# A change to a kernel

A Trainium2 kernel in raw Bass for eight cores. Each change is traced through the code before it is run; then its result is given, and at the end why.

## The inputs

From the reference program:

~~~python
kernel_name = 'mk_vit_tower_d1_tok_img2048_r4_9c4b92'
~~~

The reference program's inputs, by name, type and shape, before any split over the cores:

~~~text
x: float32 [16, 192, 64, 2]
L0_tok_log_dt: float32 [192]
L0_tok_B_ri: float32 [192, 64, 2]
L0_tok_inv_A_real: float32 [192, 64]
L0_tok_A_imag: float32 [192, 64]
L0_attn_qk_w: float32 [512, 512]
L0_attn_vg_w: float32 [1024, 512]
L0_attn_o_w: float32 [512, 512]
L0_attn_a_w: float32 [16, 512]
L0_attn_b_w: float32 [16, 512]
L0_attn_b_bias: float32 [16]
L0_attn_beta_bias: float32 [16]
L0_attn_A_log: float32 [16]
L0_attn_dt_bias: float32 [16]
L0_attn_q_conv_w: float32 [256, 1, 4]
L0_attn_k_conv_w: float32 [256, 1, 4]
L0_attn_v_conv_w: float32 [512, 1, 4]
L0_ffn_gate_up_packed: int32 [2816, 64]
L0_ffn_gate_up_scales: float16 [4, 2816]
L0_ffn_down_packed: int32 [512, 176]
L0_ffn_down_scales: float16 [11, 512]
~~~

## The kernel

This version passes the check below. Parts that the changes do not touch are left out, as marked.

~~~python
import math
from contextlib import ExitStack
import concourse.bass as bass
from concourse import mybir
F32 = mybir.dt.float32
F16 = mybir.dt.float16
F8 = mybir.dt.float8e4
I32 = mybir.dt.int32
ALU = mybir.AluOpType
ACT = mybir.ActivationFunctionType
X = mybir.AxisListType.X
CORES = 8
P = 128
B = 2
T = 192
C = 512
N = 64
H, DK, DV = 16, 16, 32
TC = P // B
NCH = T // TC
SUB = 16
NS = TC // SUB
HH, H8 = 2, 8
U = B * HH
KC = C // P
TAPS = 4
HIST = TAPS - 1
NM = 8
FF = 1408
KF = FF // P
DOWN_FIRST = 6
FG = 2 * FF
NA, NB = 16, 32
HT = T // 2
TP = 16
PC = TC // (2 * TP)
R_POWERS = ((1, 2), (2, 4), (3, 8), (4, 16))
L_POWERS = ((5, 1), (6, 2), (7, 4), (8, 8))
DVE_LEFTS = (1,)
SAMPLES = U * NS
PAIR, COLS = 2 * SUB, 3 * 2 * SUB
# ... lines 42 to 54 left out
UP_PIECES = 4
UPW = FG // UP_PIECES
# ... lines 57 to 71 left out
UP_HALF = UPW // 2
# ... lines 73 to 75 left out
def program(nc, ins, out):
    ctx = ExitStack()
    def sb(name, shape, dt=F32):
        return ctx.enter_context(nc.sbuf_tensor(name, shape, dt))
    def sem(name):
        return ctx.enter_context(nc.semaphore(name))
    def dram(name, shape):
        return nc.dram_tensor(name, shape, F32, kind="Internal").ap()
    with ctx:
        names = {"ident": P, "pairs": 2, "by_head": SPAN, "by_row": 4 * SPAN, "lower": 2 * SUB * SUB, "taps": NM * TAPS, "pair_bias": 3}
        consts = sb("consts", [P, sum(names.values())])
        ident, pairs, by_head, by_row, lower, taps, pair_bias = (
# ... lines 88 to 90 left out
        taps = taps.rearrange("p (m q) -> p m q", q=TAPS)
# ... lines 92 to 94 left out
        wab = sb("wab", [P, KC, 2 * H])
        wgu, wdn = sb("wgu", [P, KC, FG]), sb("wdn", [P, KF, C])
        work = sb("work", [P, KF * P + 4 * P + KC * P])
        hid = work[:, 0:KF * P].rearrange("p (m r) -> p m r", r=P)
        sg = work[:, KF * P:(KF + 4) * P].rearrange("p (k n) -> p k n", k=2)
# ... lines 100 to 107 stand in the diff
        stat = sb("stat", [P, NCH, 2, 16])
        cb, cv = sb("cb", [P, NM, B, HIST + TC]), sb("cv", [P, NM, P])
        ee, yy = sb("ee", [P, C]), sb("yy", [P, C])
        gate = sb("gate", [P, KC, P])
        arena = sb("arena", [P, SAMPLES * COLS + SAMPLES * 2 * PAIR])
# ... lines 113 to 116 left out
        vt, vsb = sb("vt", [P, SAMPLES, DV]), sb("vsb", [P, 2, SAMPLES, DV])
# ... lines 118 to 122 left out
        gp = sb("gp", [P, 2, 2 * SUB])
        dec = sb("dec", [P, SUB, SUB])
        am, tm = sb("am", [P, 17 * SUB]), sb("tm", [P, 17 * SUB])
# ... lines 126 to 129 left out
        state, carry, rr = sb("state", [P, U, DV]), sb("carry", [P, 3, U, DV]), sb("rr", [P, U, DV])
        osb, norms = sb("osb", [P, SAMPLES, DV]), sb("norms", [P, 3, SAMPLES])
        of = x2T
# ... lines 133 to 137 left out
        def cut(q):
            k = q % 2
            if q < UP_PIECES:
                width, nib = UPW, flat[:, 3 * UPW + k * UPW:3 * UPW + (k + 1) * UPW]
# ... lines 142 to 148 stand in the diff
        ps = ctx.enter_context(nc.psum_tensor("ps", [P, 8, 512], F32))
        hd = dram("h_scratch", (NCH, TC, NA, B, NB))
        kkd = dram("kk_scratch", (NCH, SAMPLES, H8 // 2, SUB, 2, PAIR))
        pzd = dram("pz_scratch", (NCH, P, SUB, PZ))
        block = ctx.enter_context(nc.Block())
        def sems(prefix, names):
            return [sem(prefix + n) for n in names.split()]
# ... lines 156 to 164 stand in the diff
        v_sb = sem("v_sb")
        p_z, p_e, p_one, p_ln, p_dif, p_dec, p_mask, p_pz, p_out, p_in = sems("p_", "z e one ln dif dec mask pz out in")
        r_sol, r_key, r_z, r_zp, r_ks, r_r, r_zk, r_s, r_o = sems("r_", "sol key z zp ks r zk s o")
        o_sq, o_on, o_g, o_att, o_res = sems("o_", "sq on g att res")
        f_xn, f_xTp, f_xT, f_gu, f_sg, f_hid, f_y, f_sy, f_res, f_out = sems("f_", "xn xTp xT gu sg hid y sy res out")
# ... lines 170 to 201 left out
        def dve_order(rights, lefts, codes, normalise, take, decays, growth, spans, masks, flip, invert, start, resid, renew, output, gated, attend, hidden, down):
# ... lines 203 to 215 left out
            spans(0)
            masks(0)
            take(0, 1)
            rights(4)
            invert(0)
            codes(6)
            codes(2)
            resid(0, 0)
            start(0)
            normalise(1)
            rights(5)
            renew(0, 0)
            resid(0, 1)
            renew(0, 1)
            resid(0, 2)
            renew(0, 2)
            resid(0, 3)
# ... lines 233 to 301 left out
        def pool_order(lefts, codes):
# ... lines 303 to 309 left out
            lefts(4)
            lefts(5)
            codes(2)
# ... lines 313 to 321 stand in the diff
            fetch(0)
            normalise(0)
# ... lines 324 to 330 stand in the diff
            take(0, 1)
            decays(0)
            growth(0)
            half(2)
            sums(0)
# ... lines 336 to 345 stand in the diff
            start(0, 0)
            start(0, 1)
            half(4)
# ... lines 349 to 355 stand in the diff
            take(1, 1)
            act_qk(1)
            growth(1)
            expand(1)
            opened(1)
# ... lines 361 to 409 left out
            down(1)
            hidden(2, 0)
            hidden(2, 1)
            hidden(2, 2)
            hidden(2, 3)
# ... lines 415 to 428 stand in the diff
            opened(0)
            gram(0)
            tok(3)
            start(0, 0)
            start(0, 1)
            tok(4)
            normalise(1)
            parts(0, 0)
            keys(0, 1)
            parts(0, 1)
            ab(1)
            keys(0, 2)
            parts(0, 2)
            keys(0, 3)
            parts(0, 3)
# ... lines 444 to 508 left out
        def counted(order, names):
            before, passed = {}, dict.fromkeys(names, 0)
            def noting(name):
                def piece(*at_):
                    before[(name, *at_)] = dict(passed)
                    passed[name] += 1
                return piece
# ... lines 516 to 523 stand in the diff
            if q < UP_PIECES:
                sides = lambda a: a.rearrange("p (a n) -> p a n", a=2)
                return [(sides(wgu[:, k, :])[:, :, q * UP_HALF:(q + 1) * UP_HALF], sides(value[:, k:4 * UPW:4]), sides(scale)) for k in range(KC)]
            if q == UP_PIECES:
# ... lines 528 to 530 left out
        def decoded_before(engine, q):
            passed = DECODE[:DECODE.index(q) + 1]
            engine.wait_ge(dve_decoded, sum(DVE_TILES[p] for p in passed))
            engine.wait_ge(pool_decoded, sum(POOL_TILES[p] for p in passed))
        def sample(g, b, s):
# ... lines 536 to 541 stand in the diff
            return htok[b * TC:(b + 1) * TC, c, :].rearrange("t (a l) -> t a l", l=NB)
        units = [(g, b) for g in range(HH) for b in range(B)]
        quads = [slice(PAIR * k, PAIR * (k + 1)) for k in range(P // PAIR)]
        def conv_rows(m):
# ... lines 546 to 554 left out
        def _(sp):
# ... lines 556 to 559 left out
            for dst, name in ((wqkv, "wqkv"), (wg, "wg"), (wo, "wo")):
                sp.dma_start(dst[:], ins[name].rearrange("(k p) n -> p k n", p=P)).then_inc(weights_in, 16)
            sp.dma_start(wab[:], ins["wab"].rearrange("(k p) n -> p k n", p=P)).then_inc(weights_in, 16)
            def load_codes(q):
                k = q % 2
                words_, scale, _, _ = cut(q)
                if q in FREED_BY:
                    decoded_before(sp, FREED_BY[q])
                if q < UP_PIECES:
                    cols = slice(q * UPW, (q + 1) * UPW)
                    for half in range(2):
                        sp.dma_start(words_[half * N:(half + 1) * N], ins["gup"][:, cols]).then_inc(code_in[q], 16)
                        for g in range(KC):
                            at_ = half * N + g * 16
                            sp.dma_start(scale[at_:at_ + 16], ins["gus"][g:g + 1, cols].to_broadcast([16, UPW])).then_inc(code_in[q], 16)
                elif q == UP_PIECES:
                    sp.wait_ge(a_h, NCH * PC)
                    sp.dma_start(words_[:, 0:C], ins["dnp"][0:P, :]).then_inc(code_in[q], 16)
                    for g in range(8):
                        sp.dma_start(scale[g * 16:g * 16 + 16, 0:C], ins["dns"][g:g + 1, :].to_broadcast([16, C])).then_inc(code_in[q], 16)
                else:
                    y = q - UP_PIECES - 1
                    rest = ins["dnp"][P + 16 * y:P + 16 * y + 16, :]
                    sp.dma_start(words_[:, 0:C], rest.unsqueeze(1).to_broadcast([16, 8, C])).then_inc(code_in[q], 16)
                    sp.dma_start(scale[:, 0:C], ins["dns"][8 + y:9 + y, :].to_broadcast([P, C])).then_inc(code_in[q], 16)
            def made(c):
                sp.wait_ge(a_hsb, 2 * c + 2)
                for g in range(4 if c else 2):
                    sp.dma_start(hd[c, g::4].rearrange("q a b l -> (a b) q l"), token_rows(g)).then_inc(a_hout, 16)
            def fetch(c):
                sp.wait_ge(a_hout, 16 * 4 * (c + 1))
                for b in range(B if c else 1):
                    sp.dma_start(token_major(c, b), hd[c, :, :, b, :]).then_inc(a_hin, 16)
            def evacuate(c):
                sp.wait_ge(k_sb, HH * (c + 1))
                for k, rows_ in enumerate(quads):
                    dst = kkd[c, :, k].rearrange("n j h x -> j n (h x)")
                    sp.dma_start(dst, kksb[rows_.start:rows_.start + SUB]).then_inc(k_out, 16)
# ... lines 598 to 605 left out
            def samplewise(c):
# ... lines 607 to 609 left out
                src = pzd[c].rearrange("(n h) i x -> (h i) n x", h=H8)
                sp.dma_start(pzh[:, c % 2], src).then_inc(p_in, 16)
            def down(c):
                sp.wait_ge(f_res, c + 1)
                for b in range(B):
                    sp.dma_start(out[b, c * TC:(c + 1) * TC, :], htok[b * TC:(b + 1) * TC, c, :]).then_inc(f_out, 16)
            sp_order(made, fetch, load_codes, evacuate, pairwise, invert, samplewise, down)
            sp.wait_ge(a_hout, 16 * 4 * NCH)
# ... lines 618 to 621 left out
        def _(dve):
            count = [0]
            def go(i):
                count[0] += 1
                i.then_inc(dve_done, 1)
            def settle():
                dve.wait_ge(dve_done, count[0])
# ... lines 629 to 638 stand in the diff
            k, r, bits = expw[0], expw[1], expw[2].bitcast(I32)
            def behind(n):
                dve.wait_ge(dve_done, count[0] - n)
                return dve
            halves_ = slice(0, HT), slice(HT, 2 * HT + 1)
# ... lines 644 to 711 left out
            def squares(k):
                lo, im = power_at(k), imaginary_at(k)
                both = powers[:, lo:im + 1:im - lo, :]
                dve.wait_ge(a_pow, k) if k else None
                go(behind(1).tensor_tensor(sq2, both, both, ALU.mult))
                dve.scalar_tensor_tensor(powers[:, imaginary_at(k + 1), :], powers[:, lo, :], 2.0, powers[:, im, :], ALU.mult, ALU.mult).then_inc(a_pow, 1)
# ... lines 718 to 755 left out
            dve.wait_ge(a_pow, 8)
            settle()
            dve.tensor_tensor(first[:, 0], x1[:, 0], x2[:, 0], ALU.subtract).then_inc(a_first, 1)
            dve.scalar_tensor_tensor(first[:, 1], x1[:, 1], -1.0, x2[:, 1], ALU.mult, ALU.subtract).then_inc(a_first, 1)
            dve.wait_ge(const_in, 16 * N_CONST)
            settle()
            dve.wait_ge(a_first, 2)
            dve.tensor_tensor(pair_bias[:, 1:2], pair_bias[:, 1:2], pair_bias[:, 2:3], ALU.add).then_inc(dve_set, 1)
# ... lines 764 to 770 stand in the diff
                    at_ = power_at(k)
                    full = [P, 2, TP, m]
                    old, new = right[:, :, :, 0:m], right[:, :, :, m:2 * m]
                    cross = ee[:, 0:2 * TP * m].rearrange("p (r t j) -> p r t j", r=2, j=m)
                    go(dve.tensor_tensor(new, old, powers[:, at_, cols].unsqueeze(1).unsqueeze(3).to_broadcast(full), ALU.mult))
                    step(dve.tensor_tensor(cross, right[:, ::-1, :, 0:m], powers[:, at_ + 1:at_ + 3, cols].unsqueeze(3).to_broadcast(full), ALU.mult))
                    last = dve.tensor_tensor(new, new, cross, ALU.add)
# ... lines 778 to 785 stand in the diff
                    full = [P, 2, TP, w]
                    old, new = left[:, :, :, 0:w], left[:, :, :, w:2 * w]
                    cross = ee[:, 0:2 * TP * w].rearrange("p (r t j) -> p r t j", r=2, j=w)
                    go(dve.tensor_tensor(new, old, powers[:, at_, cols].unsqueeze(1).unsqueeze(3).to_broadcast(full), ALU.mult))
                    step(dve.tensor_tensor(cross, left[:, ::-1, :, 0:w], powers[:, at_ + 1:at_ + 3, cols].unsqueeze(3).to_broadcast(full), ALU.mult))
                    last = dve.tensor_tensor(new, new, cross, ALU.add)
                    last.then_inc(a_left, 1) if k == 8 else step(last)
            def codes(q):
                src, _, nib, _ = cut(q)
# ... lines 795 to 805 stand in the diff
                    unpacking(src, spare).then_inc(unpacked, 1)
                else:
                    by = shift[:, 0:1] if q < UP_PIECES else shift[:, 1:2]
                    step(dve.tensor_scalar(nib, src, by, HIGH_NIBBLES, ALU.logical_shift_left, ALU.bitwise_and))
                    unpacking(nib, src).then_inc(unpacked, 1)
                dve.wait_ge(unpacked, DECODE.index(q) + 1)
                for tile, value, scale in coded(q)[POOL_TILES[q]:]:
                    dve.tensor_tensor(tile, value, scale, ALU.mult).then_inc(dve_decoded, 1)
# ... lines 814 to 831 left out
            def triangle(a, size):
                each = a.rearrange("p (g x) -> p g x", x=17 * 2 * size)
                at_ = [0, 17 * size, 16 * size]
                return [each[:, :, o:o + 16 * size].rearrange("p g (r q) -> p g r q", q=16)[:, :, :, 0:size] for o in at_]
            def normalise(c):
# ... lines 837 to 853 stand in the diff
            def decays(c):
                dve.wait_ge(b_zin, c + 1)
                dve.wait_ge(p_pz, c)
# ... lines 857 to 859 left out
            def growth(c):
# ... lines 861 to 866 left out
            def spans(c):
# ... lines 868 to 895 left out
            def invert(c):
# ... lines 897 to 903 left out
                turn = xm[:, 0:8].rearrange("p (g i) -> p g i", i=2)
# ... lines 905 to 933 left out
            def resid(c, s):
                n = NS * c + s
                here, by_unit, grown_k, _, decay = unit_parts(c, s)
                dve.wait_ge(p_in, 16 * (c + 1))
                dve.wait_ge(r_ks, n + 1)
                step(dve.tensor_tensor(carry[:, 0], by_unit(ps[:, 7, 0:P]), grown_k, ALU.mult))
                dve.wait_ge(v_sb, c + 1)
                dve.tensor_tensor(rr[:], carry[:, 0], vsb[:, c % 2, here, :], ALU.subtract).then_inc(r_r, 1)
                dve.wait_ge(r_s, n)
                step(dve.tensor_tensor(carry[:, 1], state[:], decay, ALU.mult))
            def renew(c, s):
# ... lines 945 to 947 left out
                dve.tensor_tensor(state[:], carry[:, 1], by_unit(ps[:, 3, 0:P]), ALU.subtract).then_inc(r_s, 1)
                step(dve.tensor_tensor(carry[:, 2], by_unit(ps[:, 3, P:2 * P]), grown_q, ALU.mult))
                dve.wait_ge(o_on, c)
                dve.tensor_tensor(osb[:, here, :], carry[:, 2], by_unit(ps[:, 3, 2 * P:3 * P]), ALU.subtract).then_inc(r_o, 1)
            def output(c):
                total, root, spare = norms[:, 0], norms[:, 1], norms[:, 2]
# ... lines 954 to 959 left out
            def gated(c):
# ... lines 961 to 965 left out
                for g in range(HH):
                    there, opened = (a[:, 2 * g:2 * g + 2, :].rearrange("p h (n i) -> p h n i", i=SUB) for a in (of, gate))
                    i = dve.tensor_tensor(there, by_sample(yy[:])[:, g], opened, ALU.mult)
                i.then_inc(o_g, 1)
            def attend(c):
                dve.wait_ge(o_att, c + 1)
                dve.tensor_tensor(htok[:, c, :], htok[:, c, :], ps[:, OUT_BANK[c], :], ALU.add).then_inc(o_res, 1)
                dve.wait_ge(o_res, c + 1)
                norm(c, 1, htok[:, c, :])
            def hidden(c, j):
# ... lines 976 to 979 left out
                dve.tensor_tensor(hid[:, m:m + w, :].rearrange("p m r -> p (m r)"), sg[:, n % 2, 0:w * P], ps[:, 4 + n % 2, 2 * P:(2 + w) * P], ALU.mult).then_inc(f_hid, 1)
            def down(c):
                st = stat[:, c, 1]
                dve.wait_ge(f_sy, c + 1)
                step(dve.tensor_scalar(st[:, 12:13], st[:, 12:13], 1.0 / C, EPS_Y / FP8_SCALE ** 4, ALU.mult, ALU.add))
                rsqrt(st[:, 13:14], st[:, 12:13], st[:, 14:15], True)
                dve.scalar_tensor_tensor(htok[:, c, :], ps[:, 6, :], st[:, 13:14], htok[:, c, :], ALU.mult, ALU.add).then_inc(f_res, 1)
# ... lines 987 to 993 stand in the diff
                i.then_inc(pool_done, 1)
            def settle():
                pool.wait_ge(pool_done, count[0])
            def step(i):
                go(i)
                settle()
            def lefts(i):
                cols = slice(i * TP, (i + 1) * TP)
# ... lines 1002 to 1008 stand in the diff
                    full = [P, 2, TP, w]
                    old, new = left[:, :, :, 0:w], left[:, :, :, w:2 * w]
                    real = powers[:, at_, cols].unsqueeze(1).unsqueeze(3).to_broadcast(full)
                    sides = powers[:, at_ + 1:at_ + 3, cols].unsqueeze(3).to_broadcast(full)
# ... lines 1013 to 1020 left out
                    step(pool.tensor_tensor(left_t[:], old[:, 0], sides[:, 1], ALU.mult))
                    pool.tensor_tensor(new[:, 1], new[:, 1], left_t[:], ALU.add).then_inc(a_left, 1)
            def codes(q):
# ... lines 1024 to 1029 stand in the diff
        @block.scalar
        def _(act):
            act.dma_start(cc[:, 0:3, :], ins["coef"]).then_inc(set_in, 16)
            act.wait_ge(sin_in, 1)
            act.activation(cc[:, 6:8, :], cc[:, 6:8, :], ACT.Sin).then_inc(sin_out, 1)
            act.wait_ge(a_pow, 4)
            act.activation(powers[:, 3:13:3, :], powers[:, 4:14:3, :], ACT.Copy, scale=-1.0).then_inc(a_neg, 1)
# ... lines 1037 to 1049 stand in the diff
                part = slice(i % PC * 128, (i % PC + 1) * 128)
                src, dst = (a.rearrange("p (h x) -> p h x", h=2)[:, :, part] for a in (ps[:, 0, :], hsb[:]))
                act.activation(dst, src, ACT.Copy).then_inc(a_hsb, 1)
            def made(c):
                act.wait_ge(a_hsb, 2 * c + 2)
                for g in range(2, 4):
                    act.dma_start(hd[c, g::4].rearrange("q a b l -> (a b) q l"), token_rows(g)).then_inc(a_hout, 16)
            def fetch(c):
                act.wait_ge(a_hout, 16 * 4 * (c + 1))
                act.dma_start(token_major(c, 1), hd[c, :, :, 1, :]).then_inc(a_hin, 16)
            def rows_used(*piece):
                n = before_act[piece]
                act.wait_ge(b_xTp, n["normalise"])
                act.wait_ge(l_sum, n["act_qk"])
                act.wait_ge(f_xTp, n["attend"])
                act.wait_ge(f_sy, n["down"])
            def normalise(c):
                st = stat[:, c, 0]
                act.wait_ge(n_scale, before_dve["normalise", c]["normalise"] + before_dve["normalise", c]["attend"] + 1)
                rows_used("normalise", c)
                act.activation(xn[:], htok[:, c, :], ACT.Identity, scale=st[:, 9:10], bias=st[:, 11:12]).then_inc(b_xn, 1)
            def turn(c):
                act.wait_ge(b_xTp, c + 1)
                act.wait_ge(b_gp, c)
                act.wait_ge(b_qkv, 2 * c)
                act.wait_ge(b_ab, c)
                act.activation(xT[:].rearrange("p k r -> p (k r)"), ps[:, 4, :], ACT.Copy).then_inc(b_xT, 1)
            def taken(c, half):
# ... lines 1078 to 1083 stand in the diff
                    act.activation(there, like(cb[:, m, :, 0:TC]), ACT.Copy, scale=taps[:, m, 0:1]).then_inc(b_tap, 1)
            def take(c, half):
                if half == 0:
                    act.wait_ge(dve_set, 1)
                    act.wait_ge(b_hist, c)
                    act.wait_ge(k_gram, HH * c)
                    act.wait_ge(k_bd, 4 * c)
                else:
                    act.wait_ge(b_vhist, c)
                    act.wait_ge(b_vadd, c)
# ... lines 1094 to 1100 stand in the diff
            def expand(c):
                act.wait_ge(b_silu, c + 1)
                if c >= 2:
                    act.wait_ge(r_zk, NS * (c - 1))
                for which in (1, 0):
                    src = cv[:, 2 * which:2 * which + 2, :].rearrange("p g (n i) -> p g n i", i=SUB)
                    for h in range(2):
                        dst = kq[:, c % 2, :, which, h * SUB:(h + 1) * SUB].rearrange("p (g n) i -> p g n i", g=HH)
                        act.activation(dst, src, ACT.Copy, scale=pairs[:, h:h + 1]).then_inc(k_bd, 1)
            def solve(c):
                act.wait_ge(p_in, 16 * (c + 1))
                act.wait_ge(r_z, HH * c)
                for h in range(2):
                    dst = tpk[:, :, 0:2 * PAIR].rearrange("p n (z x) -> p n z x", z=2)[:, :, :, h * SUB:(h + 1) * SUB]
                    src = pzh[:, c % 2, :, 0:2 * SUB].rearrange("p n (z x) -> p n z x", z=2)
                    act.activation(dst, src, ACT.Copy, scale=pairs[:, h:h + 1]).then_inc(r_sol, 1)
            def sums(c):
                act.wait_ge(l_sum, c + 1)
                act.wait_ge(p_mask, c)
                act.activation(zp[:, 2:4, :], ps[:, 5, 0:2 * SUB].rearrange("p (z i) -> p z i", z=2)[:, ::-1], ACT.Copy).then_inc(l_in, 1)
            def gates(c):
                act.wait_ge(b_ab, c + 1)
                act.wait_ge(p_pz, c)
                act.activation(zsb, ps[0:2 * H, 6, 0:P], ACT.Copy).then_inc(b_zsb, 1)
            def spread(c):
                act.wait_ge(b_zp, c + 1)
                act.wait_ge(p_z, c)
                act.activation(zp[:, 0:2, :], ps[:, 6, P:P + 2 * SUB].rearrange("p (z i) -> p z i", z=2), ACT.Copy).then_inc(b_zin, 1)
            def act_v(c):
                act.wait_ge(b_vadd, c + 1)
                if c >= 2:
                    act.wait_ge(r_r, NS * (c - 1))
                act.activation(vsb[:, c % 2], vt[:], ACT.Silu).then_inc(v_sb, 1)
            def opened(c):
                act.wait_ge(b_gp, c + 1)
                act.wait_ge(o_g, c)
                act.activation(gate[:].rearrange("p m r -> p (m r)"), ps[:, 6, :], ACT.Silu).then_inc(b_gate, 1)
            def decays(c):
                act.wait_ge(p_z, c + 1)
                act.activation(gw[:, 4:6, :], gw[:, 2:4, :], ACT.Exp).then_inc(p_e, 1)
            def growth(c):
                act.wait_ge(p_one, c + 1)
                act.activation(gw[:, 7, :], gw[:, 4, :], ACT.Ln).then_inc(p_ln, 1)
            def spans(c):
# ... lines 1145 to 1147 left out
                act.activation(gw[:, 9, :], gp[:, 0, SUB:], ACT.Exp).then_inc(p_dec, 1)
            def evacuate(c, g):
                act.wait_ge(k_out, 64 * c)
                act.wait_ge(k_gram, HH * c + g + 1)
                dst = kksb[:, g * B * NS:(g + 1) * B * NS, :].rearrange("p n (h q i) -> p n q h i", h=2, q=2)
                src = ps[:, 1 + g, :].rearrange("p (n q h i) -> p n q h i", q=2, h=2, i=SUB)
# ... lines 1154 to 1156 left out
            def start(c, g):
# ... lines 1158 to 1160 left out
                act.activation(zz[:, c % 2, g * B * NS:(g + 1) * B * NS, :].rearrange("p n x -> p (n x)"), ps[:, 1 + g, :], ACT.Copy).then_inc(r_zp, 1)
            def output(c):
# ... lines 1163 to 1165 left out
            def attend(c):
                st = stat[:, c, 1]
                act.wait_ge(n_scale, before_dve["attend", c]["normalise"] + before_dve["attend", c]["attend"] + 1)
                rows_used("attend", c)
                src = htok[:, c, :].rearrange("p (w k s) -> p k s w", k=KC, s=2)
                act.activation(xn[:].rearrange("p (k s w) -> p k s w", k=KC, s=2), src, ACT.Identity, scale=st[:, 9:10], bias=st[:, 11:12]).then_inc(f_xn, 1)
            def rotate(c):
                act.wait_ge(f_xTp, c + 1)
                act.wait_ge(f_gu, len(PAIRS) * c)
                act.activation(x2T[:].rearrange("p k r -> p (k r)"), ps[:, OUT_BANK[c], :], ACT.Copy).then_inc(f_xT, 1)
            def hidden(c, j):
# ... lines 1177 to 1181 left out
                act.activation(sg[:, n % 2, 0:w * P], ps[:, 4 + n % 2, 0:w * P], ACT.Silu, scale=FP8_SCALE).then_inc(f_sg, 1)
            def down(c):
                st = stat[:, c, 1]
# ... lines 1185 to 1191 stand in the diff
            pe.wait_ge(dve_set, 1)
            def emptied_4(*piece):
# ... lines 1194 to 1204 stand in the diff
            def emptied_6(*piece):
                n = before_pe[piece]
                pe.wait_ge(b_zsb, n["ab"])
                pe.wait_ge(b_zin, n["spread"])
                pe.wait_ge(b_gate, n["opened"])
                pe.wait_ge(o_res, min(n["attend"], IN_BANK_6))
                pe.wait_ge(f_xT, min(n["rotate"], IN_BANK_6))
                pe.wait_ge(f_res, n["down"])
            def emptied_for_attend(*piece):
# ... lines 1214 to 1216 left out
                else:
                    n = before_pe[piece]
                    pe.wait_ge(a_hsb, 2 * NCH)
                    pe.wait_ge(o_res, n["attend"])
                    pe.wait_ge(f_xT, n["rotate"])
            def transposed(dst, src, done):
                for k in range(KC):
                    i = pe.transpose(dst[:, k * P:(k + 1) * P], src[:, k * P:(k + 1) * P], ident)
                i.then_inc(done, 1)
            def product(dst, left, right, n=KC):
                for k in range(n):
# ... lines 1228 to 1242 stand in the diff
                emptied_4("normalise", c)
                transposed(ps[:, 4, :], xn[:], b_xTp)
            def project(c, half):
                pe.wait_ge(b_xT, c + 1)
                (emptied_4 if half else emptied_5)("project", c, half)
                if half == 0 and c == 0:
                    pe.wait_ge(weights_in, 16 * 4)
# ... lines 1250 to 1255 stand in the diff
                emptied_6("ab", c)
                product(ps[0:2 * H, 6, 0:P], lambda k: wab[:, k, :], lambda k: xT[:, k, :]).then_inc(b_ab, 1)
            def spread(c):
                pe.wait_ge(b_zsb, c + 1)
                emptied_6("spread", c)
# ... lines 1261 to 1266 left out
            def opened(c):
                emptied_6("opened", c)
                pe.wait_ge(weights_in, 16 * 4)
                pe.wait_ge(b_xT, c + 1)
# ... lines 1271 to 1273 left out
            def sums(c):
                pe.wait_ge(l_sq, c + 1)
                emptied_5("sums", c)
                for s in range(NS):
                    for u, (g, b) in enumerate(units):
                        at_ = g * P + b * TC + s * SUB
                        src = sq[:].rearrange("p (z x) -> p z x", z=2)[:, :, at_:at_ + SUB]
                        i = pe.matmul(ps[32 * u:32 * u + 32, 5, 0:2 * SUB], by_head[:, EARLY - H8 * s:SPAN - H8 * s], src, start=(s == 0), stop=(s == NS - 1))
                i.then_inc(l_sum, 1)
            def gram(c):
                pe.wait_ge(r_zp, HH * c)
                pe.wait_ge(b_silu, c + 1)
                pe.wait_ge(k_bd, 4 * (c + 1))
                for g in range(HH):
                    for b in range(B):
                        for s in range(NS):
                            for rows_ in quads:
                                n, at_ = sample(g, b, s), (b * NS + s) * 2 * PAIR
# ... lines 1292 to 1294 left out
            def start(c, g):
# ... lines 1296 to 1298 left out
                for at_ in range(B * NS):
                    n = g * B * NS + at_
                    for rows_ in quads:
                        i = pe.matmul(ps[rows_, 1 + g, at_ * 2 * PAIR:(at_ + 1) * 2 * PAIR], tpk[rows_, n, 0:PAIR], tpk[rows_, n, PAIR:], start=True, stop=True)
                i.then_inc(r_z, 1)
            def tiles(s):
                return [(u, u * NS + s, rows_) for u in range(U) for rows_ in quads]
            def keys(c, s):
                n = NS * c + s
                pe.wait_ge(k_bd, 4 * (c + 1))
                pe.wait_ge(r_s, n)
                for u, at_, rows_ in tiles(s):
                    i = pe.matmul(ps[rows_, 7, u * DV:(u + 1) * DV], kq[rows_, c % 2, at_, 1], state[rows_, u], start=True, stop=True)
                i.then_inc(r_ks, 1)
                pe.wait_ge(r_o, n)
                for u, at_, rows_ in tiles(s):
                    pe.matmul(ps[rows_, 3, P + u * DV:P + (u + 1) * DV], kq[rows_, c % 2, at_, 0], state[rows_, u], start=True, stop=True)
            def parts(c, s):
                n = NS * c + s
                pe.wait_ge(r_r, n + 1)
# ... lines 1319 to 1324 left out
            def warm(i):
                pe.wait_ge(r_r, before_pe["warm", i]["keys"])
                for _ in range(WARM):
                    pe.matmul(ps[:, 7, P:2 * P], ident, ident, start=True, stop=True)
            def attend(c):
                pe.wait_ge(o_g, c + 1)
                emptied_for_attend("attend", c)
                product(ps[:, OUT_BANK[c], :], lambda k: of[:, k, :], lambda k: wo[:, k, :]).then_inc(o_att, 1)
            def rotate(c):
# ... lines 1334 to 1336 left out
            def hidden(c, j):
# ... lines 1338 to 1344 left out
                for a, first in enumerate((0, FF)):
                    for e in range(w):
                        at_ = first + (m + e) * P
                        i = product(ps[:, 4 + n % 2, (2 * a + e) * P:(2 * a + e + 1) * P], lambda k: wgu[:, k, at_:at_ + P], lambda k: x2T[:, k, :])
                i.then_inc(f_gu, 1)
            def down_first(c):
# ... lines 1351 to 1354 left out
                for k in range(DOWN_FIRST):
                    pe.matmul(ps[:, 6, :], hid[:, k, :], wdn[:, k, :], start=(k == 0), stop=False)
            def down(c):
                pe.wait_ge(f_hid, len(PAIRS) * (c + 1))
# ... lines 1359 to 1365 stand in the diff
    from concourse.bass_utils import run_bass_kernel_spmd as run
    nc = bacc.Bacc("TRN2", target_bir_lowering=False, num_devices=CORES, dynamic_dma_scratch_size=1024)
    x = np.asarray(inputs["x"])
    g = {k[3:]: np.asarray(v) for k, v in inputs.items() if k.startswith("L0_")}
# ... lines 1370 to 1396 left out
    conv = np.concatenate([g["attn_q_conv_w"], g["attn_k_conv_w"], g["attn_v_conv_w"][lanes]]).reshape(NM, P, TAPS).transpose(1, 0, 2).reshape(P, NM * TAPS)
# ... lines 1398 to 1409 left out
~~~

## The check

Each version is built for the chip and then run in the instruction-level simulator with its race detector on. The run must end, and the outputs must be finite and agree with the reference within bounds. A version can fail by a data race, a semaphore race, a deadlock, NaN or inf, wrong values, a read of memory that it has not written, or a refusal by the build. The simulator fills memory that was never written with NaN and refuses most reads of bytes that still belong to an earlier tile. The race detector takes semaphore waits and drains, with what follows from them, as order. Queue order serves between TensorE's matmuls and transposes, except in the row-tile case below; on another engine it does not order a compute instruction's write after an earlier compute instruction's read, whatever the distance. It also counts as data races, when nothing orders them, two engines on one PSUM bank and 32-partition quadrant, reads included; two matmuls from different row tiles of one tiling mode into one bank and quadrant; and two Pool instructions in which different Q7 cores both read or both write the same 16 partitions, the cores being counted from each operand's start partition. A wait on an engine's compute instruction covers its earlier compute instructions. Most reads of SBUF or PSUM bytes last written under another tensor's name are refused, padding included.

## Change 1, to the kernel above

~~~diff
--- before.py
+++ after.py
@@ -100,8 +100,7 @@
         x2T = work[:, (KF + 4) * P:].rearrange("p (k r) -> p k r", r=P)
         powers = sb("powers", [P, 26, HT])
         first = sb("first", [P, 2, HT, B])
-        right, left = sb("right", [P, 2, TP, NB]), sb("left", [P, 2, TP, NA * B])
-        padded = sb("padded", [P, 2, TP, 2, NB])
+        rights_, lefts_ = sb("right", [P, 2, 2, TP, NB]), sb("left", [P, 2, 2, TP, NA * B])
         left_t = sb("left_t", [P, TP, NA])
         htok, xn, xT = sb("htok", [P, NCH, C]), sb("xn", [P, C]), sb("xT", [P, KC, P])
         hsb, sq = sb("hsb", [P, C]), xn
@@ -142,7 +141,7 @@
                 code_, scale_ = flat[:, k * UPW:(k + 1) * UPW], flat[:, 2 * UPW + k * UPW // 2:2 * UPW + (k + 1) * UPW // 2]
             else:
                 width = C
-                own = padded[:].rearrange("p r t h l -> p (r t h l)") if q == UP_PIECES else work
+                own = rights_[:].rearrange("p k r t l -> p (k r t l)") if q == UP_PIECES else work
                 code_, scale_ = own[:, k * C:(k + 1) * C], own[:, 2 * C + k * C // 2:2 * C + (k + 1) * C // 2]
                 nib = own[:, 3 * C:4 * C]
             return code_.bitcast(I32), scale_.bitcast(F16), nib.bitcast(I32), width
@@ -156,9 +155,9 @@
         const_in, weights_in, exp_in, set_in, x_in, dve_set, sin_in, sin_out = sems("", "const_in weights_in exp_in set_in x_in dve_set sin_in sin_out")
         code_in = [sem("code_in%d" % q) for q in range(len(TILES))]
         unpacked, dve_decoded, pool_decoded = (sem(n) for n in ("unpacked", "dve_decoded", "pool_decoded"))
-        a_pow, a_neg, a_first, a_zero, a_right, a_left, a_pad, a_h, a_hsb, a_hout, a_hin = sems("a_", "pow neg first zero right left pad h hsb hout hin")
+        a_pow, a_neg, a_first, a_right, a_left, a_h, a_hsb, a_hout, a_hin = sems("a_", "pow neg first right left h hsb hout hin")
         n_scale = sem("n_scale")
-        b_xn, b_xTp, b_xT, b_qkv, b_cb, b_tap, b_conv, b_silu, b_hist, b_vadd, b_vhist = sems("b_", "xn xTp xT qkv cb tap conv silu hist vadd vhist")
+        b_xn, b_xTp, b_xT, b_qkv, b_cb, b_tap, b_conv, b_silu, b_hist, b_vadd, b_vhist, b_diag, b_mixed = sems("b_", "xn xTp xT qkv cb tap conv silu hist vadd vhist diag mixed")
         b_ab, b_zsb, b_zp, b_zin, b_gp, b_gate = sems("b_", "ab zsb zp zin gp gate")
         l_sq, l_sum, l_in = sems("l_", "sq sum in")
         k_bd, k_gram, k_sb, k_out, k_in, k_t = sems("k_", "bd gram sb out in t")
@@ -313,9 +312,9 @@
             codes(7)
             codes(3)
             codes(4)
-        def act_order(pad, half, made, fetch, normalise, turn, take, act_qk, expand, solve, sums, gates, spread, act_v, opened, decays, growth, spans, evacuate, start, output, attend, rotate, hidden, down):
-            pad(0)
-            pad(1)
+        def act_order(diagonals, half, made, fetch, normalise, turn, take, act_qk, expand, solve, sums, gates, spread, act_v, opened, decays, growth, spans, evacuate, start, output, attend, rotate, hidden, down):
+            diagonals(0)
+            diagonals(1)
             half(0)
             half(1)
             made(0)
@@ -324,7 +323,6 @@
             turn(0)
             take(0, 0)
             gates(0)
-            pad(2)
             spread(0)
             act_qk(0)
             expand(0)
@@ -336,10 +334,8 @@
             evacuate(0, 0)
             spans(0)
             evacuate(0, 1)
-            pad(3)
             act_v(0)
             half(3)
-            pad(4)
             opened(0)
             solve(0)
             normalise(1)
@@ -349,7 +345,6 @@
             turn(1)
             gates(1)
             output(0)
-            pad(5)
             spread(1)
             take(1, 0)
             decays(1)
@@ -415,14 +410,16 @@
             hidden(2, 4)
             hidden(2, 5)
             down(2)
-        def pe_order(tok, normalise, project, ab, spread, opened, sums, gram, start, keys, parts, attend, rotate, hidden, down_first, down, warm):
+        def pe_order(tok, normalise, project, conv, ab, spread, opened, sums, gram, start, keys, parts, attend, rotate, hidden, down_first, down, warm):
             tok(0)
             tok(1)
             normalise(0)
             project(0, 0)
+            conv(0)
             ab(0)
             spread(0)
             project(0, 1)
+            conv(1)
             tok(2)
             keys(0, 0)
             sums(0)
@@ -516,8 +513,8 @@
             order(*(noting(name) for name in names))
             return before
         before_dve = counted(dve_order, ("rights", "lefts", "codes", "normalise", "take", "decays", "growth", "spans", "masks", "flip", "invert", "start", "resid", "renew", "output", "gated", "attend", "hidden", "down"))
-        before_act = counted(act_order, ("pad", "half", "made", "fetch", "normalise", "turn", "take", "act_qk", "expand", "solve", "sums", "gates", "spread", "act_v", "opened", "decays", "growth", "spans", "evacuate", "start", "output", "attend", "rotate", "hidden", "down"))
-        before_pe = counted(pe_order, ("tok", "normalise", "project", "ab", "spread", "opened", "sums", "gram", "start", "keys", "parts", "attend", "rotate", "hidden", "down_first", "down", "warm"))
+        before_act = counted(act_order, ("diagonals", "half", "made", "fetch", "normalise", "turn", "take", "act_qk", "expand", "solve", "sums", "gates", "spread", "act_v", "opened", "decays", "growth", "spans", "evacuate", "start", "output", "attend", "rotate", "hidden", "down"))
+        before_pe = counted(pe_order, ("tok", "normalise", "project", "conv", "ab", "spread", "opened", "sums", "gram", "start", "keys", "parts", "attend", "rotate", "hidden", "down_first", "down", "warm"))
         def coded(q):
             value = cut(q)[2].bitcast(F8)
             scale = cut(q)[1]
@@ -536,6 +533,14 @@
             return (g * B + b) * NS + s
         def by_sample(a):
             return a.rearrange("p (g n h i) -> p g h n i", g=HH, h=2, i=SUB)
+        def diagonal(m, q):
+            at_ = q // 2 * FF + (3 - m // 4) * UP_HALF + q % 2 * P
+            return wgu[:, m % 4, at_:at_ + P]
+        def diagonals_read(engine, q):
+            if q == 3:
+                engine.wait_ge(b_conv, 1)
+            if q == 2:
+                engine.wait_ge(b_mixed, 1)
         def token_rows(g):
             return hsb[32 * g:32 * g + NA * B, :].rearrange("p (q l) -> p q l", l=NB)
         def token_major(c, b):
@@ -629,10 +634,10 @@
             def step(i):
                 go(i)
                 settle()
-            for a in (cb[:, :, :, 0:HIST], state[:], gp[:], tm[:], ps[:, 1:3, :], right[:, 1, :, 0]):
+            for a in (cb[:, :, :, 0:HIST], state[:], gp[:], tm[:], ps[:, 1:3, :], rights_[:, :, 1, :, 0]):
                 go(dve.memset(a, 0.0))
             settle()
-            go(dve.memset(right[:, 0, :, 0], 1.0))
+            go(dve.memset(rights_[:, :, 0, :, 0], 1.0))
             step(dve.memset(tm[:, 0:256:17], 1.0))
             dve.wait_ge(exp_in, 16)
             ai, br, bi, ar, t1, t2, s_, c_, em, er, ei, t3, fr, fi = (cc[:, i, :] for i in range(14))
@@ -764,7 +769,9 @@
             dve.wait_ge(dve_set, 1)
             def rights(i):
                 cols = slice(i * TP, (i + 1) * TP)
-                dve.wait_ge(a_pad, 2 * i)
+                right = rights_[:, i % 2]
+                if i >= 2:
+                    dve.wait_ge(a_h, i - 1)
                 dve.wait_ge(a_neg, 1)
                 step(dve.tensor_copy(right[:, :, :, 1], powers[:, 0:2, cols]))
                 for k, m in R_POWERS:
@@ -778,8 +785,10 @@
                     last.then_inc(a_right, 1) if k == 4 else step(last)
             def lefts(i):
                 cols = slice(i * TP, (i + 1) * TP)
+                left = lefts_[:, i % 2]
                 dve.wait_ge(a_neg, 2)
-                dve.wait_ge(a_h, i)
+                if i >= 2:
+                    dve.wait_ge(a_h, i - 1)
                 step(dve.tensor_copy(left[:, :, :, 0:B], first[:, :, cols, :]))
                 for k, m in L_POWERS:
                     at_, w = power_at(k), m * B
@@ -795,11 +804,12 @@
                 dve.wait_ge(code_in[q], 16 * CODE_LOADS[q])
                 if q in UNPACK_AFTER:
                     decoded_before(dve, UNPACK_AFTER[q])
+                diagonals_read(dve, q)
                 def unpacking(part, spare):
                     step(dve.tensor_scalar(spare, part, MAGNITUDES, 2, ALU.bitwise_and, ALU.logical_shift_right))
                     return dve.scalar_tensor_tensor(part, part, SIGNS, spare, ALU.bitwise_and, ALU.bitwise_or)
                 if q == UP_PIECES:
-                    spare = padded[:].rearrange("p r t h l -> p (r t h l)")[:, C:2 * C].bitcast(I32)
+                    spare = rights_[:].rearrange("p k r t l -> p (k r t l)")[:, C:2 * C].bitcast(I32)
                     step(dve.tensor_scalar(nib, src, 4, HIGH_NIBBLES, ALU.logical_shift_left, ALU.bitwise_and))
                     step(dve.tensor_scalar(src, src, HIGH_NIBBLES, None, ALU.bitwise_and))
                     step(unpacking(nib, spare))
@@ -837,17 +847,21 @@
                 dve.wait_ge(a_hin, 16 * B * (c + 1))
                 norm(c, 0, htok[:, c, :])
             def take(c, half):
-                dve.wait_ge(b_tap, NM * c + 4 * half + 4)
+                if c:
+                    dve.wait_ge(b_tap, NM * (c - 1) + 4 * half + 4)
                 ms = range(4 * half, 4 * half + 4)
-                for q in range(1, TAPS):
+                for q in range(1, TAPS if c else 0):
                     for m in ms:
                         there, like = conv_rows(m)
                         i = dve.scalar_tensor_tensor(there, like(cb[:, m, :, q:q + TC]), taps[:, m, q:q + 1], there, ALU.mult, ALU.add)
                         i.then_inc(b_conv, 1) if half == 0 and (q, m) == (TAPS - 1, ms[-1]) else go(i)
                     settle()
                 if half:
+                    if c == 0:
+                        dve.wait_ge(b_mixed, 1)
                     dve.wait_ge(v_sb, c)
-                    dve.transpose(vt[:].rearrange("p n v -> p (n v)"), cv[:, 4:8, :].rearrange("p m r -> p (m r)")).then_inc(b_vadd, 1)
+                    mixed = cv[:, 4:8, :].rearrange("p m r -> p (m r)") if c else ps[:, 4, :]
+                    dve.transpose(vt[:].rearrange("p n v -> p (n v)"), mixed).then_inc(b_vadd, 1)
                 dve.wait_ge(b_vadd if half else b_conv, c + 1)
                 dve.tensor_copy(cb[:, ms[0]:ms[-1] + 1, :, 0:HIST], cb[:, ms[0]:ms[-1] + 1, :, TC:TC + HIST]).then_inc(b_vhist if half else b_hist, 1)
             full = [P, SUB, SUB]
@@ -987,7 +1001,6 @@
             dve_order(rights, lefts, codes, normalise, take, decays, growth, spans, masks, flip, invert, start, resid, renew, output, gated, attend, hidden, down)
         @block.gpsimd
         def _(pool):
-            pool.memset(padded[:], 0.0).then_inc(a_zero, 1)
             count = [0]
             def go(i):
                 count[0] += 1
@@ -1002,7 +1015,9 @@
                 pool.wait_ge(a_first, 2)
                 pool.wait_ge(a_neg, 2)
                 pool.wait_ge(a_pow, 8)
-                pool.wait_ge(a_h, i)
+                left = lefts_[:, i % 2]
+                if i >= 2:
+                    pool.wait_ge(a_h, i - 1)
                 step(pool.tensor_copy(left[:, :, :, 0:B], first[:, :, cols, :]))
                 for k, m in L_POWERS:
                     at_, w = power_at(k), m * B
@@ -1024,6 +1039,7 @@
                 pool.wait_ge(unpacked, DECODE.index(q) + 1)
                 if q == UP_PIECES:
                     decoded_before(pool, UNPACK_AFTER[q])
+                diagonals_read(pool, q)
                 for tile, value, scale in coded(q)[:POOL_TILES[q]]:
                     pool.tensor_tensor(tile, value, scale, ALU.mult).then_inc(pool_decoded, 1)
             pool_order(lefts, codes)
@@ -1037,13 +1053,10 @@
             act.wait_ge(a_pow, 8)
             act.activation(powers[:, 16:26:3, :], powers[:, 15:25:3, :], ACT.Copy, scale=-1.0).then_inc(a_neg, 1)
             act.wait_ge(const_in, 16 * N_CONST)
-            act.wait_ge(a_zero, 1)
-            def pad(i):
-                act.wait_ge(a_right, i + 1)
-                act.wait_ge(a_h, i)
-                for h in range(2):
-                    part = slice(h * N, (h + 1) * N)
-                    act.activation(padded[part, :, :, h, :], right[part], ACT.Copy).then_inc(a_pad, 1)
+            def diagonals(half):
+                for m in range(4 * half, 4 * half + 4):
+                    for q in range(TAPS):
+                        act.activation(diagonal(m, q), ident, ACT.Copy, scale=taps[:, m, q:q + 1]).then_inc(b_diag, 1)
             def half(i):
                 act.wait_ge(a_h, i + 1)
                 act.wait_ge(a_hout, 16 * 4 * (i // PC))
@@ -1078,6 +1091,8 @@
                 ms = slice(4 * half, 4 * half + 4)
                 act.wait_ge(b_qkv, 2 * c + half + 1)
                 act.activation(cb[:, ms, :, HIST:], ps[:, 5 - half, :].rearrange("p (m b t) -> p m b t", m=4, b=B), ACT.Copy).then_inc(b_cb, 1)
+                if c == 0:
+                    return
                 act.wait_ge(b_cb, 2 * c + half + 1)
                 for m in range(4 * half, 4 * half + 4):
                     there, like = conv_rows(m)
@@ -1094,7 +1109,8 @@
                 taken(c, half)
             def act_qk(c):
                 act.wait_ge(b_conv, c + 1)
-                act.activation(cv[:, 0:4, :], cv[:, 0:4, :], ACT.Silu).then_inc(b_silu, 1)
+                mixed = cv[:, 0:4, :].rearrange("p m r -> p (m r)")
+                act.activation(mixed, mixed if c else ps[:, 5, :], ACT.Silu).then_inc(b_silu, 1)
                 act.wait_ge(b_silu, c + 1)
                 rows_used("act_qk", c)
                 act.activation(sq[:], cv[:, 0:4, :].rearrange("p m r -> p (m r)"), ACT.Square).then_inc(l_sq, 1)
@@ -1185,7 +1201,7 @@
                 act.wait_ge(f_y, c + 1)
                 rows_used("down", c)
                 act.activation(xn[:], ps[:, 6, :], ACT.Square, accum_out=st[:, 12:13]).then_inc(f_sy, 1)
-            act_order(pad, half, made, fetch, normalise, turn, take, act_qk, expand, solve, sums, gates, spread, act_v, opened, decays, growth, spans, evacuate, start, output, attend, rotate, hidden, down)
+            act_order(diagonals, half, made, fetch, normalise, turn, take, act_qk, expand, solve, sums, gates, spread, act_v, opened, decays, growth, spans, evacuate, start, output, attend, rotate, hidden, down)
         @block.tensor
         def _(pe):
             pe.wait_ge(const_in, 16 * N_CONST)
@@ -1194,11 +1210,13 @@
                 n = before_pe[piece]
                 pe.wait_ge(b_xT, n["normalise"])
                 pe.wait_ge(b_cb, n["project"] // 2 * 2)
+                pe.wait_ge(b_vadd, n["conv"] // 2)
                 if n["hidden"]:
                     pe.wait_ge(f_hid, (n["hidden"] + 1) // 2 * 2 - 1)
             def emptied_5(*piece):
                 n = before_pe[piece]
                 pe.wait_ge(l_in, n["sums"])
+                pe.wait_ge(b_silu, min(n["conv"], 1))
                 if n["project"]:
                     pe.wait_ge(b_cb, (n["project"] + 1) // 2 * 2 - 1)
                 pe.wait_ge(f_hid, n["hidden"] // 2 * 2)
@@ -1228,15 +1246,17 @@
                     i = pe.matmul(dst, left(k), right(k), start=(k == 0), stop=(k == n - 1))
                 return i
             def tok(i):
-                pe.wait_ge(a_zero, 1)
-                pe.wait_ge(a_hsb, i)
-                pe.wait_ge(a_pad, 2 * i + 2)
+                pe.wait_ge(a_right, i + 1)
+                if i >= 2:
+                    pe.wait_ge(a_hsb, i - 1)
                 pe.wait_ge(a_left, i + 1)
                 for t in range(TP):
                     g, q = t % 4, i % PC * (TP // 4) + t // 4
-                    dst = ps[32 * g:32 * g + 32, 0, :].rearrange("p (h x) -> p h x", h=2)[:, :, q * NB:(q + 1) * NB]
-                    pe.matmul(dst, left[:, 0, t, :], padded[:, 0, t, :, :], start=True, stop=False)
-                    x = pe.matmul(dst, left[:, 1, t, :], padded[:, 1, t, :, :], start=False, stop=True)
+                    for r in range(2):
+                        for h in range(2):
+                            part = slice(h * N, (h + 1) * N)
+                            dst = ps[32 * g:32 * g + 32, 0, (h * 8 + q) * NB:(h * 8 + q + 1) * NB]
+                            x = pe.matmul(dst, lefts_[part, i % 2, r, t, :], rights_[part, i % 2, r, t, :], start=(r == 0), stop=(r == 1))
                 x.then_inc(a_h, 1)
             def normalise(c):
                 pe.wait_ge(b_xn, c + 1)
@@ -1250,6 +1270,18 @@
                 for m in range(4 * half, 4 * half + 4):
                     i = product(ps[:, 5 - half, (m % 4) * P:(m % 4 + 1) * P], lambda k: wqkv[:, k, m * P:(m + 1) * P], lambda k: xT[:, k, :])
                 i.then_inc(b_qkv, 1)
+            def conv(half):
+                pe.wait_ge(b_cb, half + 1)
+                pe.wait_ge(b_diag, 4 * TAPS * (half + 1))
+                (emptied_4 if half else emptied_5)("conv", half)
+                for m in range(4 * half, 4 * half + 4):
+                    if half:
+                        dst = by_sample(ps[:, 4, :])[:, m // 2 % 2, m % 2].rearrange("p (b s) i -> p b s i", b=B)
+                    else:
+                        dst = ps[:, 5, m * P:(m + 1) * P].rearrange("p (b s i) -> p b s i", b=B, i=SUB)
+                    for q in range(TAPS):
+                        i = pe.matmul(dst, diagonal(m, q), cb[:, m, :, q:q + TC].rearrange("p b (s i) -> p b s i", i=SUB), start=(q == 0), stop=(q == TAPS - 1))
+                i.then_inc(b_mixed if half else b_conv, 1)
             def ab(c):
                 pe.wait_ge(b_xT, c + 1)
                 pe.wait_ge(weights_in, 16 * 4)
@@ -1359,7 +1391,7 @@
                 for k in range(DOWN_FIRST, KF):
                     i = pe.matmul(ps[:, 6, :], hid[:, k, :], wdn[:, k, :], start=False, stop=(k == KF - 1))
                 i.then_inc(f_y, 1)
-            pe_order(tok, normalise, project, ab, spread, opened, sums, gram, start, keys, parts, attend, rotate, hidden, down_first, down, warm)
+            pe_order(tok, normalise, project, conv, ab, spread, opened, sums, gram, start, keys, parts, attend, rotate, hidden, down_first, down, warm)
 def kernel(**inputs):
     import numpy as np
     import concourse.bacc as bacc
~~~

### Trace

1. Diff, in order.
- `padded` goes; `rights_` and `lefts_` gain a two-slot axis.
- `cut`: the `UP_PIECES` staging moves from `padded` to `rights_`.
- Semaphores: `a_zero` and `a_pad` go; `b_diag` and `b_mixed` arrive.
- ACT order: `pad` is replaced by `diagonals(0)`, `diagonals(1)`. PE order: `conv(0)` and `conv(1)` are added.
- `diagonal` places scaled identities in `wgu`; `diagonals_read` guards code pieces 3 and 2.
- DVE: memsets cover both slots; `rights` and `lefts` use slot `i % 2` and wait `a_h >= i - 1`.
- DVE `take`: chunk 0 skips the tap sums; its `vt` transpose reads PSUM bank 4.
- Pool: the memset goes; `lefts` and `codes` change likewise.
- ACT: `taken(0, .)` returns early; `act_qk(0)` reads bank 5.
- PE: `emptied_4` and `emptied_5` gain waits; `tok` becomes 64-row matmuls with a later `a_hsb` wait; `conv` is new.

2. Space. Old: `right` 2·16·32 = 1024 fp32, `left` 1024, `padded` 2048, total 4096. New: 2048 + 2048 = 4096. No growth. The staging view needs 4·C = 2048 elements, exactly the size of `rights_`. SP loads it after `a_h >= NCH * PC` = 6, so every `tok` has finished reading. Closed.

3. Slot reuse. `rights(0)` and `rights(1)` use slots 0 and 1 with no wait. `rights(2)` waits `a_h >= 1`, meaning `tok(0)` finished reading slot 0; `rights(5)` waits 4, meaning `tok(3)`. The `lefts` waits match. Column 0 of both `rights_` slots comes from the memsets. `tok(i)` waits `a_right >= i + 1` and `a_left >= i + 1`. SBUF slots are covered.

4. Diagonals. FF = 1408, UP_HALF = 352. For m = 0..3 the columns are 1056..1311 and 2464..2719, inside piece 3; for m = 4..7 they are 704..959 and 2112..2367, inside piece 2. Could decoding overwrite them before PE reads them? `if q == 3: engine.wait_ge(b_conv, 1)` and the `b_mixed` wait for q = 2 stand on both DVE and Pool before the tile writes. They are written before PE reads: `diagonals` makes 16 increments per half, and `conv(half)` waits 16·(half + 1). The names match, and `ident` and `taps` follow ACT's `const_in` wait.

5. Convolution banks. `conv(0)` overwrites bank 5 after `b_cb >= 1`, which ACT posts when its copy out of bank 5 is done; `conv(1)` overwrites bank 4 after `b_cb >= 2`. `act_qk(0)` reads bank 5 after `b_conv >= 1`, and DVE transposes bank 4 after `b_mixed >= 1`. Later, `emptied_5` waits `b_silu >= 1` and `emptied_4` waits `b_vadd >= 1`. In `conv` each m runs its four taps before the next m's `start=True`, so clearing the bank's bits hurts no open group. K is 128 throughout. `cb` columns 0..2 are zeroed by the memset, and the history copy waits `b_conv` or `b_vadd`. Clean on the printed lines.

6. A cycle? `conv(1)` needs `b_cb = 2`, from ACT `take(0, 1)`, which waits `b_vhist >= 0` and `b_qkv >= 2`; `project(0, 1)` is ahead on PE. DVE's `take(0, 1)` then gets `b_mixed`. `rights(4)` needs `a_h >= 3`, from `tok(2)`, which follows `conv(1)` and needs `a_hsb >= 1`. Nothing closes a cycle here, though parts of the orders are left out.

7. `tok` against ACT on bank 0. The old line was `pe.wait_ge(a_hsb, i)`. Now `if i >= 2: pe.wait_ge(a_hsb, i - 1)`. Trip i = 0: PE writes bank 0, the q = 0..3 strips, and raises `a_h` to 1. ACT `half(0)` waits `a_h >= 1` and copies `ps[:, 0, :]` in `part` 0..127 of each 256-column half. Trip i = 1: PE waits only `a_right >= 2` and `a_left >= 2`, then writes bank 0, strips q = 4..7. Is anything ordering that after `half(0)`'s read? `rights(1)` and `lefts(1)` have no wait on `a_h` or `a_hsb`. The columns are disjoint, but the bank and all four quadrants are the same. The Trainium skill's PSUM page says a different address in the same bank and quadrant still collides. Middle trip: `tok(3)` waits `a_hsb >= 2`, leaving `half(2)`'s read unordered by its own lines. Even the first pair is an unordered PE write and ACT read.

8. `tok`'s row tiles. For each t, `part` is 0..63 for h = 0 and 64..127 for h = 1, with M = NA·B = 32 columns. For t = 0, g = 0: both h write partitions 0..31 of bank 0, columns 0..31 and 256..287, from row tiles 0 and 64 of one tiling mode. The four matmuls follow each other with no wait. The skill's PSUM page says different row tiles may not access one bank together and that software must synchronise them; queue order is no help in the check either. This holds at every t. The old form kept K = 128 over a zero-padded operand, so it had one row tile.

9. Group bits in the same loop. The order is r0h0 start, r0h1 start, r1h0, r1h1. The second start clears the bits of the whole bank in quadrant g, so r1h0 finds clear bits and overwrites the r = 0 sum. By the PSUM page's zero-region rule, the h = 0 half loses a term. On a chip the values would be wrong as well.

10. Ranking. The row-tile pair in `tok(0)` is certain on every schedule and comes at PE's first piece of work. The `tok(1)`/`half(0)` bank conflict is another unordered pair. The overwritten partial sum is a third fault. The forecast is a PSUM data race reported at the first `tok`.

Verdict before the run: it fails with a data race (chance of passing: 2 in 100).

### Result

The version failed with a data race.

~~~text
PsumBankConflict: PSUM bank conflict (core 0): PE WRITE(ps) and the earlier PE WRITE(ps) both use PSUM bank 0, partitions 0-31, and nothing orders them: the earlier instruction is PE instruction #1 and engine PE is only synchronized with PE instructions through #0. PSUM collision: two Tensor Engine matmuls from different row tiles (stationary operands at SBUF partitions 0 and 64, tiling mode 64x32) write the same PSUM bank quadrant (partitions 0-31 and 0-31) without ordering. The PE array runs different row tiles of one tiling mode concurrently; on trn2 this is NRT error 1004 (PSUM_COLLISION) at 4 or more fp32 columns per matmul and silently wrong sums at 1-2 columns.
Prior Instruction I-2222 :  PE Matmult wait:S[a_left]>=1 out=[dt.float32@ps_set:[[4096, 32], [1, 32]]] in=[dt.float32@right_set:[[2048, 64], [1, 32]], dt.float32@left_set:[[2048, 64], [1, 32]]] start_tensor_calc=True stop_tensor_calc=False tile_size=(64, 32) tile_position=(0, 0) 
Current Instruction I-2223 :  PE Matmult out=[dt.float32@ps_set+256:[[4096, 32], [1, 32]]] in=[dt.float32@right_set+131072:[[2048, 64], [1, 32]], dt.float32@left_set+131072:[[2048, 64], [1, 32]]] start_tensor_calc=True stop_tensor_calc=False tile_size=(64, 32) tile_position=(64, 0) 
~~~

## Trying a fix

Step 8 found it: I-2222 and I-2223 are tok(0)'s h = 0 and h = 1 at t = 0, row tiles 0 and 64. Steps 7 and 9 hold too. Repair needs separated halves and `a_hsb >= i`; `a_left` also lost the order between Pool and DVE increments.

~~~diff
--- before.py
+++ after.py
@@ -156,5 +156,5 @@
         code_in = [sem("code_in%d" % q) for q in range(len(TILES))]
         unpacked, dve_decoded, pool_decoded = (sem(n) for n in ("unpacked", "dve_decoded", "pool_decoded"))
-        a_pow, a_neg, a_first, a_right, a_left, a_h, a_hsb, a_hout, a_hin = sems("a_", "pow neg first right left h hsb hout hin")
+        a_pow, a_neg, a_first, a_right, a_left, a_side, a_h, a_hsb, a_hout, a_hin = sems("a_", "pow neg first right left side h hsb hout hin")
         n_scale = sem("n_scale")
         b_xn, b_xTp, b_xT, b_qkv, b_cb, b_tap, b_conv, b_silu, b_hist, b_vadd, b_vhist, b_diag, b_mixed = sems("b_", "xn xTp xT qkv cb tap conv silu hist vadd vhist diag mixed")
@@ -798,4 +798,6 @@
                     go(dve.tensor_tensor(new, old, powers[:, at_, cols].unsqueeze(1).unsqueeze(3).to_broadcast(full), ALU.mult))
                     step(dve.tensor_tensor(cross, left[:, ::-1, :, 0:w], powers[:, at_ + 1:at_ + 3, cols].unsqueeze(3).to_broadcast(full), ALU.mult))
+                    if k == 8:
+                        dve.wait_ge(a_left, i)
                     last = dve.tensor_tensor(new, new, cross, ALU.add)
                     last.then_inc(a_left, 1) if k == 8 else step(last)
@@ -1035,4 +1037,5 @@
                     step(pool.tensor_tensor(new[:, 0], new[:, 0], left_t[:], ALU.add))
                     step(pool.tensor_tensor(left_t[:], old[:, 0], sides[:, 1], ALU.mult))
+                    pool.wait_ge(a_left, i)
                     pool.tensor_tensor(new[:, 1], new[:, 1], left_t[:], ALU.add).then_inc(a_left, 1)
             def codes(q):
@@ -1248,15 +1251,16 @@
             def tok(i):
                 pe.wait_ge(a_right, i + 1)
-                if i >= 2:
-                    pe.wait_ge(a_hsb, i - 1)
+                pe.wait_ge(a_hsb, i)
                 pe.wait_ge(a_left, i + 1)
-                for t in range(TP):
-                    g, q = t % 4, i % PC * (TP // 4) + t // 4
-                    for r in range(2):
-                        for h in range(2):
-                            part = slice(h * N, (h + 1) * N)
-                            dst = ps[32 * g:32 * g + 32, 0, (h * 8 + q) * NB:(h * 8 + q + 1) * NB]
+                for h in range(2):
+                    part = slice(h * N, (h + 1) * N)
+                    if h:
+                        pe.wait_ge(a_side, i + 1)
+                    for t in range(TP):
+                        g, q = t % 4, i % PC * (TP // 4) + t // 4
+                        dst = ps[32 * g:32 * g + 32, 0, (h * 8 + q) * NB:(h * 8 + q + 1) * NB]
+                        for r in range(2):
                             x = pe.matmul(dst, lefts_[part, i % 2, r, t, :], rights_[part, i % 2, r, t, :], start=(r == 0), stop=(r == 1))
-                x.then_inc(a_h, 1)
+                    x.then_inc(a_h if h else a_side, 1)
             def normalise(c):
                 pe.wait_ge(b_xn, c + 1)
~~~

The wait on `a_side` puts every row-tile-0 matmul before the first from row tile 64; `a_hsb >= i` orders the next trip after both halves and after ACT's read. Each group now closes before the next start. The `a_left` waits make increment i + 1 follow increment i; they ask less than the old `a_h` waits, so no cycle is expected. One semaphore is added. The remaining risk is the new convolution and the left-out lines. Chance of passing: 77 in 100.

The patched version passed the check.

The run confirms the three changes together, not on a chip; none was tested alone, so the run does not show that the `a_left` waits were needed. The patch cures the collision: one wait on `a_side` parts the row tiles within a trip, and `a_hsb >= i` parts them from one trip to the next. It gives up overlap between the 64-row halves, and `a_hsb >= i` gives up that of `tok(i)` with ACT's copy of the trip before. The double slots, the 64-row operands and the new convolution stay.

## Why change 1 failed

Matmuls from different row tiles of one tiling mode may not write one PSUM bank and quadrant together, and queue order does not serve between them: so say the PSUM page, the check's rule and the message. Before the change, one 128-row operand per matmul kept a single row tile in bank 0.

A chip would be harmed: the page and the message give error 1004 at 4 or more fp32 columns, and these matmuls write 32.

The trace in hindsight. The forecast was right, and step 8 decided it. Step 3 is false in "SBUF slots are covered": Pool's `lefts(0)` and DVE's `lefts(1)` can now run together, and both increment `a_left`, so DVE's increment can meet `tok(0)`'s wait for 1 before slot 0 is filled (not run). The lines in which Pool reaches `lefts(0)` and DVE reaches `lefts(1)` are left out. The patched version makes each last increment wait for the count before it.

Step 7's second fault, `half` against the next `tok`, was real by the code but not reported; the patched version has `pe.wait_ge(a_hsb, i)` again. Step 9's lost term follows from the zero region (not run); with `h` outermost each group closes before the next start in its quadrant. Step 6 rested partly on left-out orders; the patched version ran to its end, so with its waits no cycle closes.

To carry over. When a full-height matmul is split into 64-row operands, check that matmuls from different row tiles of one tiling mode never share a PSUM bank and quadrant without a wait or an explicit drain between them. When slots let two producers run ahead together, check that one count does not stand for both.
